# A change to a kernel

A Trainium2 kernel in raw Bass. Each change is traced through the code before it is run; then its result is given, and at the end why.

## The inputs

The reference program's inputs, by name, type and shape:

~~~text
L0_attn_inp: float32 [8, 512, 128]
L0_attn_W_logA: float32 [16, 1, 8]
L0_attn_b_logA: float32 [16, 1]
L0_attn_W_XBC: float32 [16, 136, 8]
L0_attn_b_XBC: float32 [16, 136]
L0_attn_W_gate: float32 [16, 8, 8]
L0_attn_b_gate: float32 [16, 8]
L0_attn_W_out: float32 [128, 128]
L0_attn_b_out: float32 [128]
L0_ffn_wqkv: float32 [2, 128, 1536]
L0_ffn_q_scale: float32 [2, 64]
L0_ffn_k_scale: float32 [2, 64]
L0_ffn_wo: float32 [2, 512, 128]
L0_ffn_ln_g: float32 [2, 128]
L0_ffn_ln_b: float32 [2, 128]
L0_ffn_w1: float32 [2, 128, 682]
L0_ffn_b1: float32 [2, 682]
L0_ffn_w2: float32 [2, 341, 128]
L0_ffn_b2: float32 [2, 128]
~~~

## The kernel

This version passes the check below. Parts that the changes do not touch are left out, as marked.

~~~python
from contextlib import ExitStack
import concourse.bass as bass
from concourse import mybir
F32 = mybir.dt.float32
BF16 = mybir.dt.bfloat16
F32R = mybir.dt.float32r
ALU = mybir.AluOpType
ACT = mybir.ActivationFunctionType
AX = mybir.AxisListType
NB, T, D = 8, 512, 128
P = 128
NT = T // P
MH, CH, NS = 16, D // 16, 64
PAIRS = MH // 2
HQ = 4
XW = 160
PARTS = 80
EPS = 1e-5
HEADS, DH, WIN, DEPTH = 8, 64, 64, 2
HID = D * 4 * 2 // 3
F_QKV, F_O, F_1 = 0, 1536, 2048
F_2 = F_1 + 2 * HID
F_N = F_2 + 3 * P
FADE_N = (NT - 2) * D
OUT_AT, TURN_AT, TURN1_AT, LOG_A_AT = 2, 7, 8, 10
GATE_AT = 6
C_ID, C_CAUSAL, C_MASK, C_MASK0, C_CENTRE, C_NAT, C_OWN, C_HEADS = 0, 128, 256, 384, 512, 640, 768, 1024
C_SCAN = C_HEADS + 2 * MH
C_TAB = C_SCAN + T
C_SEL = C_TAB + 4 * NT * 64
C_N = C_SEL + MH * P
W_B, W_C, W_G, W_LA = 0, 1024, 2048, 2176
W_SPLIT = W_LA + MH
W_X, W_O, W_BB, W_BC, W_BG, W_BLA = (W_SPLIT + n for n in (0, 128, 256, 264, 272, 273))
W_N = W_BLA + 1
def mixer_phase(nc, x, wm, rows, consts, X1, XT, cst, loads, loaded):
    with ExitStack() as ctx:
        def sb(name, shape, dt=F32):
            return ctx.enter_context(nc.sbuf_tensor(name, shape, dt))
        def sem(name):
            return ctx.enter_context(nc.semaphore(name))
# ... lines 42 to 71 left out
        BT = sb("m_BT", [P, PAIRS, T])
        sel_f = BT[:, :, :].rearrange("p a t -> p (a t)")[:, 0:MH * P]
        CT = sb("m_CT", [P, PAIRS, T])
        w_whole = CT[:, :, :].rearrange("p a t -> p (a t)")[:, 0:W_SPLIT]
        decay = sb("m_decay", [P, 4, T])
        AG = sb("m_AG", [P, 4, T])
# ... lines 78 to 86 left out
        psP = [ctx.enter_context(nc.psum_tensor(f"m_ring{i}", [P, 512], F32)) for i in range(2)]
        psD = [ctx.enter_context(nc.psum_tensor(f"m_diff{i}", [P, 512], F32)) for i in range(2)]
        psG = [ctx.enter_context(nc.psum_tensor(f"m_G{i}", [P, 512], F32)) for i in range(2)]
        psY = ctx.enter_context(nc.psum_tensor("m_Y", [P, 512], F32))
        psI = ctx.enter_context(nc.psum_tensor("m_I", [P, 512], F32))
# ... lines 92 to 104 left out
        def counted(name, n):
            return name, sem("m_" + name), n
# ... lines 107 to 123 left out
        def has(eng, c, s, k=None):
            _, semaphore, n = c
            assert k is None or k > -n
            eng.wait_ge(semaphore, (s + 1) * n + (n if k is None else k))
# ... lines 128 to 132 left out
        def ring_wait_free(eng, name, s):
            b, u = place[name]
            before, k = read_by[held[b][u - 1]]
            has(eng, before, s, k if u else k - before[2])
            return ring_banks[b]
        def ring_wait_full(eng, name, s):
            b, u = place[name]
            eng.wait_ge(ring_full[b], (s + 1) * uses[b] + u + 1)
            return ring_banks[b]
        def filled(mm, name):
            mm.then_inc(ring_full[place[name][0]], 1)
# ... lines 144 to 151 left out
        def credit(eng, who):
            for _, semaphore, n in producers[who]:
                eng.sem_inc(semaphore, n)
        def over_sequences(eng, first, body, last):
            first()
            body(0, False, True)
            with eng.Fori(1, NB - 1) as s:
                body(s, True, True)
            body(NB - 1, True, False)
            last()
        block = ctx.enter_context(nc.Block())
        @block.sync
        def _(sp):
            sp.dma_start(X1[:, 0:NT, :], x[0].rearrange("(t p) d -> p t d", p=P)).then_inc(s_x, 16)
            sp.dma_start(cst[:, :], consts[:, 0:C_TAB]).then_inc(s_const, 16)
            sp.dma_start(w_whole, wm[:, 0:W_SPLIT]).then_inc(s_w, 16)
            sp.dma_start(w_rest[:, :], wm[:, W_SPLIT:]).then_inc(s_w, 16)
            sp.dma_start(sel_f, consts[:, C_SEL:C_N]).then_inc(s_sel, 16)
            sp.dma_start(bias_o[:, :], rows[1:2, :].broadcast_to([P, D])).then_inc(s_bias, 16)
            sp.dma_start(bias_x[:, :], rows[0:1, :].broadcast_to([P, D])).then_inc(s_bias, 16)
            for s in range(1, NB):
                sp.wait_ge(s_x, 16 * s)
                sp.dma_start(X1[:, s * NT:(s + 1) * NT, :],
                             x[s].rearrange("(t p) d -> p t d", p=P)).then_inc(s_x, 16)
            for to, source in loads:
                sp.dma_start(to, source).then_inc(loaded, 16)
# ... lines 178 to 183 left out
            def product(out, at, n):
                for i, (wp, xp) in enumerate(((0, 0), (0, 1), (1, 0))):
                    mm = pe.matmul(out, w_parts[wp][:, at:at + n], xnT_parts[xp][:, :], start=(i == 0), stop=(i == 2))
                return mm
            def turn_norm(n, s):
                has(pe, norm_done[n]["xn"], s)
                for t in range(NT):
                    mm = pe.transpose(psI[:, t * P:(t + 1) * P], xn[n][:, t, :], ident)
                mm.then_inc((xT_full, x1T_full)[n][1], 1)
            def turn_first(s):
                has(pe, xT2_done, s - 1, 0)
                has(pe, la_done, s - 1)
                turn_norm(0, s)
            def log_a_of(s):
                has(pe, xnT_rest_done, s)
                pe.wait_ge(s_w, 32)
                pe.wait_ge(split_done, 2)
                product(psI[0:MH, :], W_LA, MH).then_inc(la_full[1], 1)
            def project_out(s):
                has(pe, mix_done, s)
                for t in range(NT):
                    mm = pe.matmul(psI[:, t * P:(t + 1) * P], y_gated[:, t * P:(t + 1) * P], w_rest[:, W_O - W_SPLIT:W_O - W_SPLIT + D],
                                   start=True, stop=True)
                mm.then_inc(o_full[1], 1)
            def turn_second(s):
                has(pe, x1_done, s)
                turn_norm(1, s)
            def intra(h, s):
                g, j = h // HQ, h % HQ
                has(pe, ag_done, s, h + 1)
                if h == 0:
                    has(pe, xs_done, s)
                    has(pe, mix_done, s, 0)
                for c in range(NT):
                    mm = pe.matmul(psY[32 * g:32 * g + 32, c * P:(c + 1) * P],
                                   x_spread[:, c * HQ + g, 32 * j:32 * j + 32], AG[:, h % 4, c * P:(c + 1) * P],
                                   start=(j == 0 and c == 0), stop=(j == HQ - 1), skip_group_check=True)
                mm.then_inc(y_full[1], 1)
# ... lines 222 to 256 left out
            def first():
                turn_first(0)
                log_a_of(0)
# ... lines 260 to 324 left out
            def last():
                intra(MH - 1, NB - 1)
                project_out(NB - 1)
                turn_second(NB - 1)
            over_sequences(pe, first, body, last)
        @block.scalar
        def _(act):
            credit(act, "act")
            def squares(s):
                done = norm_done[0]
                has(act, done["centred"], s)
                has(act, done["ve"], s, -1)
                act.activation(csq[0][:, :, :], centred[0][:, :, :], ACT.Square).then_inc(done["csq"][1], 1)
            def xnT_of(s):
                has(act, xT_full, s)
                act.activation(xnT_parts[0][:, :], psI[:, :], ACT.Copy).then_inc(xnT_done[1], 1)
                act.activation(xnT[:, :], psI[:, :], ACT.Copy).then_inc(xnT_done[1], 1)
            def log_a_of(s):
                has(act, la_full, s)
                has(act, cum_done, s, 0)
                act.activation(log_a[:, :], psI[0:MH, :], ACT.Identity,
                               bias=w_rest[0:MH, W_BLA - W_SPLIT:W_BLA - W_SPLIT + 1]).then_inc(la_done[1], 1)
            def second_norm(s):
                has(act, x1T_full, s)
                act.activation(XT[:, bass.ds(s * T, T)], psI[:, :], ACT.Copy).then_inc(xT2_done[1], 1)
            def first():
                squares(0)
# ... lines 352 to 406 left out
            def last():
                second_norm(NB - 1)
            over_sequences(act, first, body, last)
        @block.gpsimd
        def _(pool):
            credit(pool, "pool")
            pool.memset(half_neg[:, :], -0.5).then_inc(zeroed, 1)
            pool.memset(cum_parts[:, :], 0.0).then_inc(zeroed, 1)
            pool.memset(x_spread[:, :, :], 0.0).then_inc(zeroed, 1)
            pool.wait_ge(zeroed, 3)
            def inverse_root(n, s):
                has(pool, norm_done[n]["ve"], s)
                pool.tensor_tensor(rstd[n][:, :], var_eps[n][:, :], half_neg[:, :],
                                   ALU.pow).then_inc(norm_done[n]["rstd"][1], 1)
            def body(s, before, after):
                if before:
                    inverse_root(1, s - 1)
                pool.wait_ge(s_x, (s + 1) * 16)
                pool.wait_ge(s_bias, 32)
                has(pool, x1_done, s, 0)
                pool.tensor_tensor(x_plus[:, :].rearrange("p (t d) -> p t d", d=D), X1[:, bass.ds(s * NT, NT), :],
                                   bias_o[:, :].unsqueeze(1).broadcast_to([P, NT, D]), ALU.add).then_inc(plus_done[1], 1)
                if after:
                    inverse_root(0, s + 1)
            over_sequences(pool, lambda: inverse_root(0, 0), body, lambda: inverse_root(1, NB - 1))
        @block.vector
        def _(dve):
            credit(dve, "dve")
            def norm(n, s, step):
                done = norm_done[n]
                tiles = X1[:, bass.ds(s * NT, NT), :]
                def spread(v):
                    return v.unsqueeze(2).broadcast_to([P, NT, D])
# ... lines 440 to 444 left out
                elif step == 1:
# ... lines 446 to 448 left out
                    dve.tensor_tensor(centred[n][:, :, :], tiles, spread(mean[n][:, :]),
                                      ALU.subtract).then_inc(done["centred"][1], 1)
                elif step == 2:
                    has(dve, done["csq"], s)
# ... lines 453 to 461 left out
            def rest_of_xnT(s):
                has(dve, xnT_done, s)
                has(dve, gate_done, s - 1)
                dve.tensor_tensor(xnT_parts[1][:, :], psI[:, :], xnT_parts[0][:, :].bitcast(F32),
                                  ALU.subtract).then_inc(xnT_rest_done[1], 1)
            def cumulate(s):
                has(dve, part_done, s, 0)
                has(dve, rest_done, s, 0)
                has(dve, la_done, s)
                dve.tensor_tensor_scan(cum[:, :], cst[0:MH, C_SCAN:C_SCAN + T], log_a[:, :], 0.0, ALU.mult,
                                       ALU.add).then_inc(cum_done[1], 1)
# ... lines 473 to 485 left out
            def add_output(s):
                has(dve, plus_done, s)
                has(dve, o_full, s)
                dve.tensor_tensor(X1[:, bass.ds(s * NT, NT), :], psI[:, :].rearrange("p (t d) -> p t d", d=D),
                                  x_plus[:, :].rearrange("p (t d) -> p t d", d=D), ALU.add).then_inc(x1_done[1], 1)
                has(dve, x1_done, s)
                for step in range(4):
                    norm(1, s, step)
                    if step == 1:
                        has(dve, norm_done[1]["centred"], s)
                        dve.tensor_tensor(csq[1][:, :, :], centred[1][:, :, :], centred[1][:, :, :],
                                          ALU.mult).then_inc(norm_done[1]["csq"][1], 1)
# ... lines 498 to 524 left out
            def first():
                dve.wait_ge(s_x, 16)
                for step in range(4):
                    norm(0, 0, step)
                dve.wait_ge(split_done, 1)
                dve.tensor_tensor(w_parts[1][:, :], w_whole, w_parts[0][:, :].bitcast(F32),
                                  ALU.subtract).then_inc(split_done, 1)
                rest_of_xnT(0)
                dve.wait_ge(s_const, 16)
                cumulate(0)
                dve.wait_ge(zeroed, 3)
                dve.wait_ge(s_bias, 32)
            def body(s, before, after):
# ... lines 538 to 548 left out
                has(dve, part_done, s, 1)
                dve.tensor_tensor(rest1[:, :], cum[:, :], cum_parts[0:MH, :], ALU.subtract).then_inc(rest_done[1], 1)
                if before:
                    combine(s - 1, 1)
# ... lines 553 to 555 left out
                has(dve, part_done, s, 2)
                dve.tensor_tensor(rest2[:, :], rest1[:, :], part2[:, :], ALU.subtract).then_inc(rest_done[1], 1)
                has(dve, rest_done, s, 2)
                dve.tensor_copy(cum_parts[64:64 + MH, :], rest2[:, :]).then_inc(part_done[1], 1)
# ... lines 560 to 580 left out
            def last():
                combine(NB - 1, 0)
                combine(NB - 1, 1)
                add_output(NB - 1)
            over_sequences(dve, first, body, last)
def layers_phase(nc, wf, consts, X1, XT, given, out):
    with ExitStack() as ctx:
        def sb(name, shape, dt=F32):
            return ctx.enter_context(nc.sbuf_tensor(name, shape, dt))
        def ps(name):
            return ctx.enter_context(nc.psum_tensor(name, [P, 512], F32))
        def sem(name):
            return ctx.enter_context(nc.semaphore(name))
# ... lines 594 to 601 left out
        w1s_parts = [sb(f"f_w1s_part{i}", [P, DEPTH, 2 * HID], F32R) for i in range(2)]
        hT_parts = [sb(f"f_hT_part{i}", [P, T], F32R) for i in range(2)]
        h2n_parts = [sb(f"f_h2n_part{i}", [P, T], F32R) for i in range(2)]
        b1s = sb("f_b1s", [P, DEPTH, 6])
# ... lines 606 to 621 left out
        PT = sb("f_PT", [P, 8, P])
# ... lines 623 to 628 left out
        var_eps = sb("f_var_eps", [P, NT])
        rstd = sb("f_rstd", [P, NT])
        one_dth = sb("f_one_dth", [P, 1])
        h2n = sb("f_h2n", [P, T])
        y_last = sb("f_y_last", [P, T])
        hid = sb("f_hid", [P, 3, T])
        ps0, ps1, ps2, psF, psE, psO, psU, psW = (ps(f"f_bank{i}") for i in range(8))
        psS, psV = (psE, psO), (psU, psW)
        ident, centring = cst[:, C_ID:C_ID + P], cst[:, C_CENTRE:C_CENTRE + P]
        masks = [cst[:, m:m + P] for m in (C_MASK0, C_MASK)]
        def counted(name, n):
            return sem("f_" + name), n
        s_setup, tab_loaded, w_loaded = sem("f_s_setup"), sem("f_tab_loaded"), sem("f_w_loaded")
        wqkv_done, w1s_done = sem("f_wqkv_done"), sem("f_w1s_done")
        b1_full, b1_done, tab_done = sem("f_b1_full"), sem("f_b1_done"), sem("f_tab_done")
        hT_done, hT_rest_done = counted("hT_done", 1), counted("hT_rest_done", 1)
        q_full, k_full, v_full = counted("q_full", 4), counted("k_full", 4), counted("v_full", 4)
        shift_done = [counted(f"shift_done{u}", 32 if u < NT - 1 else 16) for u in range(NT)]
        sq_done, qk_done, v_done = counted("sq_done", 8), counted("qk_done", 8), counted("v_done", 4)
        ssq_done, cos_done, sin_done = counted("ssq_done", 12), counted("cos_done", 8), counted("sin_done", 8)
        rnorm_done, rot_done, unit_done = counted("rnorm_done", 4), counted("rot_done", 8), counted("unit_done", 4)
        tq_full, tk_full = counted("tq_full", 4), counted("tk_full", 4)
        tq_done, tk_done = counted("tq_done", 4), counted("tk_done", 4)
        sim_full = counted("sim_full", 8)
        masked_done, top_done, less_done = counted("masked_done", 8), counted("top_done", 8), counted("less_done", 8)
        probs_done = counted("probs_done", 8)
        pt_full, pt_done = counted("pt_full", 8), counted("pt_done", 8)
        pv_full, rden_done, o_done = counted("pv_full", 8), counted("rden_done", 8), counted("o_done", 8)
        ot_full, ot_done = counted("ot_full", 4), counted("ot_done", 4)
        f_full = counted("f_full", 12)
        x2_done, h2_done, h2c_done, h2sq_done = (counted(n, 1) for n in ("x2_done", "h2_done", "h2c_done", "h2sq_done"))
        ve_done, rstd_done, h2n_done, h2n_first_done, h2n_rest_done = (
            counted(n, 1) for n in ("ve_done", "rstd_done", "h2n_done", "h2n_first_done", "h2n_rest_done"))
        gelu_done, hid_done = counted("gelu_done", 3), counted("hid_done", 3)
        y_done, out_done, s_out = counted("y_done", 1), counted("out_done", 1), sem("f_s_out")
        f_order = {"wo": (x2_done, 1), "centre": (h2sq_done, 1), "var": (ve_done, 1), "rstd": (h2n_done, 1),
                   "g0": (gelu_done, 1), "g1": (gelu_done, 2), "g2": (gelu_done, 3),
                   "a0": (hid_done, 1), "a1": (hid_done, 2), "a2": (hid_done, 3), "y": (y_done, 1),
                   "out": (out_done, 1)}
        names = list(f_order)
        producers = {
            "pe": [q_full, k_full, v_full, tq_full, tk_full, sim_full, pt_full, pv_full, ot_full, f_full],
            "act": [hT_done, h2n_first_done, sq_done, qk_done, v_done, tq_done, tk_done, probs_done, pt_done, ot_done, h2_done,
                    h2c_done, h2sq_done, gelu_done],
            "dve": [hT_rest_done, h2n_rest_done, ssq_done, cos_done, sin_done, masked_done, top_done, less_done, rden_done, o_done, x2_done,
                    ve_done, h2n_done, hid_done, y_done, out_done],
            "pool": [rnorm_done, rot_done, unit_done, rstd_done],
            "sp": shift_done,
        }
        def credit(eng, who):
            for semaphore, n in producers[who]:
                eng.sem_inc(semaphore, n)
        def has(eng, c, G, k=None):
            l, s = G
            assert k is None or k > -c[1]
            eng.wait_ge(c[0], (l * NB + s + 1) * c[1] + (c[1] if k is None else k))
        def f_bank(eng, name, G):
            i = names.index(name)
            before, k = f_order[names[i - 1]]
            has(eng, before, G, k if i else k - before[1])
            return psF
        def f_wait(eng, name, G):
            has(eng, f_full, G, names.index(name) + 1)
            return psF
        def place(l, n):
            return divmod(l * NB + n, NB) if 0 <= l * NB + n < DEPTH * NB else None
        def tile_back(l, s, t, back):
            ds, at = divmod(t - back, NT)
            G = place(l, s + ds) if isinstance(s, int) else (l, s + ds)
            return G and (G, at)
        def seq_back(l, s, back):
            return place(l, s - back) if isinstance(s, int) else (l, s - back)
        slots = {(2, 3): ("wo", 1), (2, 4): ("centre", 1), (3, 2): ("var", 1), (3, 3): ("rstd", 1),
                 (0, 2): ("g0", 2), (0, 3): ("g1", 2), (0, 4): ("g2", 2),
                 (1, 1): ("a0", 2), (1, 2): ("a1", 2), (1, 3): ("a2", 2), (2, 1): ("y", 2), (2, 2): ("out", 2)}
        def f_slot(l, s, t, n, do):
            if (t, n) in slots:
                name, back = slots[t, n]
                G = seq_back(l, s, back)
                if G:
                    do(name, G)
        def over_layers(eng, body, after=lambda l, s: None):
            for l in range(DEPTH):
                for s in (0, 1):
                    body(l, s)
                    after(l, s)
                with eng.Fori(2, NB - 1) as s:
                    body(l, s)
                body(l, NB - 1)
            for s in (NB, NB + 1):
                body(DEPTH - 1, s)
        def rows_of(c):
            return min(P, HID - c * P)
        block = ctx.enter_context(nc.Block())
        @block.sync
        def _(sp):
            sp.dma_start(tab[:, :, :, :].rearrange("p a t d -> p (a t d)"), consts[:, C_TAB:C_SEL]).then_inc(tab_loaded, 16)
            for l in range(1, DEPTH):
                sp.dma_start(w[l][:, :], wf[l]).then_inc(w_loaded, 16)
            credit(sp, "sp")
            def body(l, s):
                for t in range(NT):
                    now = tile_back(l, s, t, 0)
                    if now:
                        G, u = now
                        has(sp, v_done, G, u + 1)
                        has(sp, pv_full, G, 2 * u - 6)
                        sp.dma_start(V_prev[WIN:P, u, :, :], V_here[0:WIN, u, :, :]).then_inc(shift_done[u][0], 16)
                        if u < NT - 1:
                            has(sp, pv_full, G, 2 * u - 4)
                            sp.dma_start(V_prev[0:WIN, u + 1, :, :], V_here[WIN:P, u, :, :]).then_inc(shift_done[u][0], 16)
                G = seq_back(l, s, 2)
                if G and G[0] == DEPTH - 1:
                    has(sp, out_done, G)
                    sp.dma_start(out[bass.ds(G[1], 1)].rearrange("a (t p) d -> p (a t) d", p=P),
                                 X1[:, bass.ds(G[1] * NT, NT), :]).then_inc(s_out, 16)
            over_layers(sp, body)
            sp.wait_ge(s_out, 16 * NB)
        @block.tensor
        def _(pe):
# ... lines 749 to 751 left out
            def first_bias(l):
                for c in range(6):
                    r, at = rows_of(c % 3), F_1 + (c // 3) * HID + (c % 3) * P
                    mm = pe.matmul(psF[0:r, c:c + 1], w[l][:, at:at + r], vec[:, l, 7:8], start=True, stop=True)
                mm.then_inc(b1_full, 1)
            first_bias(0)
            def after(l, s):
                if s == 1 and l + 1 < DEPTH:
                    pe.wait_ge(w_loaded, 16 * (DEPTH - 1))
                    has(pe, h2n_done, (l, 0))
                    first_bias(l + 1)
            def product(out, stationary, moving):
                for i, (a, b) in enumerate(((0, 0), (0, 1), (1, 0))):
                    mm = pe.matmul(out, stationary(a), moving(b), start=(i == 0), stop=(i == 2))
                return mm
            def half(name, G):
                bank = f_bank(pe, name, G)
                if name == "wo":
                    has(pe, ot_done, G)
                    pe.wait_ge(b1_done, 2 * (G[0] + 1))
                    for p in range(4):
                        mm = pe.matmul(bank[:, :], w[G[0]][:, F_O + p * P:F_O + (p + 1) * P], oT[:, p, :], start=(p == 0),
                                       stop=(p == 3))
                elif name == "centre":
                    has(pe, h2_done, G)
                    mm = pe.matmul(bank[:, :], centring, h2T[:, :], start=True, stop=True)
                elif name == "var":
                    has(pe, h2sq_done, G)
                    for t in range(NT):
                        mm = pe.matmul(bank[:, t:t + 1], h2sq[:, t * P:(t + 1) * P], one_dth[:, :], start=True, stop=True)
                elif name == "rstd":
                    has(pe, rstd_done, G)
                    for t in range(NT):
                        mm = pe.matmul(bank[:, t * P:(t + 1) * P], rstd[:, t:t + 1].broadcast_to([P, P]), ident,
                                       start=True, stop=True)
                elif name == "out":
                    if G[0] < DEPTH - 1:
                        pe.sem_inc(f_full[0], 1)
                        return
                    for t in range(NT):
                        mm = pe.transpose(bank[:, t * P:(t + 1) * P], y_last[:, t * P:(t + 1) * P], ident)
                elif name == "y":
                    has(pe, hid_done, G)
                    for c in range(3):
                        r = rows_of(c)
                        mm = pe.matmul(bank[:, :], w[G[0]][0:r, F_2 + c * P:F_2 + (c + 1) * P], hid[0:r, c, :],
                                       start=(c == 0), stop=(c == 2))
                else:
                    has(pe, h2n_rest_done, G)
                    if name == "g0":
                        pe.wait_ge(w1s_done, 3 * (G[0] + 1))
                        pe.wait_ge(b1_done, 2 * min(DEPTH, G[0] + 2))
                    c = int(name[1])
                    r, at = rows_of(c), (HID if name[0] == "g" else 0) + c * P
                    mm = product(bank[0:r, :], lambda a: w1s_parts[a][:, G[0], at:at + r], lambda b: h2n_parts[b][:, :])
                mm.then_inc(f_full[0], 1)
            def body(l, s):
                for t in range(NT):
                    now, b1, b2, b3 = (tile_back(l, s, t, k) for k in range(4))
                    if now:
                        G, u = now
                        has(pe, hT_rest_done, G)
                        if u == 0:
                            pe.wait_ge(wqkv_done, 2 * (G[0] + 1))
                        def project(out, at):
                            return product(out, lambda a: hT_parts[a][:, u * P:(u + 1) * P],
                                           lambda b: wqkv_parts[b][:, G[0], at:at + 512])
                        if not b2:
# ... lines 820 to 852 left out
                    if b3:
                        G, u = b3
                        has(pe, o_done, G, 2 * u + 2)
                        if now:
                            has(pe, qk_done, G, 2 * (u + 3) + 2)
                        else:
# ... lines 859 to 862 left out
                    if b2:
                        G, u = b2
                        has(pe, shift_done[u], G)
                        for e in range(2):
                            has(pe, pt_done, G, 2 * u + e + 1)
                            has(pe, o_done, G, 2 * u + e - 1)
                            for p in range(4):
                                for win, V in enumerate((V_prev, V_here)):
# ... lines 871 to 893 left out
        def _(act):
            credit(act, "act")
            act.wait_ge(s_setup, 9)
            def shifted(dst, G, done):
                act.activation(dst[0:64, :], XT[0:64, bass.ds(G[1] * T, T)], ACT.Copy)
                act.activation(dst[64:P, 1:T], XT[64:P, bass.ds(G[1] * T, T - 1)],
                               ACT.Copy).then_inc(done[0], 1)
            def tokens_of(G):
                if G[0]:
                    has(act, y_done, (G[0] - 1, G[1]))
                shifted(hT_parts[0], G, hT_done)
            def first_part_wqkv(l):
                if l:
                    act.wait_ge(w_loaded, 16 * (DEPTH - 1))
                act.activation(wqkv_parts[0][:, l, :], w[l][:, 0:F_O], ACT.Copy).then_inc(wqkv_done, 1)
            def first_part_w1(l):
                if l:
                    act.wait_ge(w1s_done, 3 * l)
                act.activation(w1s[:, :], w[l][:, F_1:F_1 + 2 * HID], ACT.Copy, scale=vec[:, l, 6:7]).then_inc(w1s_done, 1)
                act.wait_ge(w1s_done, l * 3 + 1)
                act.activation(w1s_parts[0][:, l, :], w1s[:, :], ACT.Copy).then_inc(w1s_done, 1)
# ... lines 915 to 917 left out
            def after(l, s):
                if (l, s) == (0, 0):
                    first_part_w1(0)
                elif s == 1 and l + 1 < DEPTH:
                    first_part_wqkv(l + 1)
                    first_part_w1(l + 1)
            def half(name, G):
                if name == "wo":
                    has(act, x2_done, G)
                    shifted(h2T, G, h2_done)
                elif name == "centre":
                    bank = f_wait(act, name, G)
                    has(act, h2n_done, G, 0)
                    act.activation(h2c[:, :], bank[:, :], ACT.Copy).then_inc(h2c_done[0], 1)
                    act.activation(h2sq[:, :], bank[:, :], ACT.Square).then_inc(h2sq_done[0], 1)
                elif name == "rstd":
                    has(act, h2n_done, G)
                    has(act, hid_done, G, 0)
                    act.activation(h2n_parts[0][:, :], h2n[:, :], ACT.Copy).then_inc(h2n_first_done[0], 1)
                elif name[0] == "g":
                    bank, c = f_wait(act, name, G), int(name[1])
                    r = rows_of(c)
                    has(act, hid_done, G, 0)
                    act.activation(hid[0:r, c, :], bank[0:r, :], ACT.Gelu, bias=b1s[0:r, G[0], 3 + c:4 + c]).then_inc(gelu_done[0], 1)
            def body(l, s):
                for t in range(NT):
                    now, b1, b2, b3 = (tile_back(l, s, t, k) for k in range(4))
                    if now:
                        G, u = now
                        def take(half_of, bank, full):
                            has(act, full, G, u + 1)
                            has(act, ssq_done, G, 3 * u - 1 - half_of)
                            act.activation(sq[:, half_of, :], bank[:, :], ACT.Square).then_inc(sq_done[0], 1)
                            has(act, sin_done, G, 2 * u - half_of)
                            act.activation(qk[:, half_of, :], bank[:, :], ACT.Copy).then_inc(qk_done[0], 1)
                        take(1, ps0, k_full)
# ... lines 954 to 957 left out
                    if b2:
                        for e in range(2):
                            h = slice(e * 4, e * 4 + 4)
                            has(act, less_done, b2[0], 2 * b2[1] + e + 1)
                            has(act, pt_full, b2[0], 2 * b2[1] + e - 1)
                            act.activation(probs[:, h, :], masked[:, h, :], ACT.Exp).then_inc(probs_done[0], 1)
                    f_slot(l, s, t, 1, half)
                    if now:
                        take(0, ps2, q_full)
                    if b2:
# ... lines 968 to 974 left out
                    if b1:
# ... lines 976 to 981 left out
                        act.activation(kT[:, :, WIN + u * P:WIN + (u + 1) * P], ps1[:, :].rearrange("p (a b) -> p a b", a=4),
                                       ACT.Copy).then_inc(tk_done[0], 1)
                    if t == NT - 1 and seq_back(l, s, -1):
                        tokens_of(seq_back(l, s, -1))
                    if b3:
                        G, u = b3
                        has(act, ot_full, G, u + 1)
                        act.activation(oT[:, :, u * P:(u + 1) * P], ps2[:, :].rearrange("p (a b) -> p a b", a=4),
                                       ACT.Copy).then_inc(ot_done[0], 1)
                    f_slot(l, s, t, 3, half)
                    f_slot(l, s, t, 4, half)
            over_layers(act, body, after)
        @block.gpsimd
        def _(pool):
            credit(pool, "pool")
            for n, (part, value) in enumerate((
                    (half_neg[:, :], -0.5), (one_dth[:, :], 1 / D), (hT_parts[0][64:P, 0:1].bitcast(F32), 0.0), (hT_parts[1][64:P, 0:1].bitcast(F32), 0.0), (h2T[64:P, 0:1], 0.0), (kT[:, :, 0:WIN], 0.0),
                    (V_prev[0:WIN, 0, :, 0:DH], 0.0), (V_prev[0:WIN, 0, :, DH:DH + 1], 1.0),
                    (V_here[:, :, :, DH:DH + 1], 1.0))):
                pool.memset(part, value).then_inc(s_setup, 1)
                pool.wait_ge(s_setup, n + 1)
            def half(name, G):
                if name == "var":
                    has(pool, ve_done, G)
                    has(pool, h2n_done, G, 0)
                    pool.tensor_tensor(rstd[:, :], var_eps[:, :], half_neg[:, 0:NT], ALU.pow).then_inc(rstd_done[0], 1)
            def body(l, s):
                for t in range(NT):
                    now = tile_back(l, s, t, 0)
                    if not now:
                        f_slot(l, s, t, 2, half)
                    else:
                        G, u = now
                        for n, i in ((1, 1), (2, 0)):
                            if n == 2:
                                f_slot(l, s, t, 2, half)
                            part = slice(i * 512, (i + 1) * 512)
                            has(pool, sin_done, G, 2 * u + n)
                            has(pool, tk_full, G, u)
                            pool.tensor_tensor(qk_n[:, part], by_cos[:, part], by_sin[:, part],
                                               ALU.add).then_inc(rot_done[0], 1)
                        has(pool, ssq_done, G, 3 * u + 3)
                        has(pool, unit_done, G, u)
                        pool.tensor_tensor(rnorm[:, :], ssq_c[:, :], half_neg[:, :], ALU.pow).then_inc(rnorm_done[0], 1)
                        has(pool, rot_done, G, 2 * u + 2)
                        has(pool, rnorm_done, G, u + 1)
                        heads = qk_n[:, :].rearrange("p (h d) -> p h d", d=DH)
                        pool.tensor_tensor(heads, heads, rnorm[:, :].unsqueeze(2).broadcast_to([P, 2 * HEADS, DH]),
                                           ALU.mult).then_inc(unit_done[0], 1)
            over_layers(pool, body)
        @block.vector
        def _(dve):
            credit(dve, "dve")
            dve.wait_ge(loaded, loads)
            dve.wait_ge(s_setup, 9)
            def rest_of_wqkv(l):
                dve.wait_ge(wqkv_done, 2 * l + 1)
                dve.tensor_tensor(wqkv_parts[1][:, l, :], w[l][:, 0:F_O], wqkv_parts[0][:, l, :].bitcast(F32),
                                  ALU.subtract).then_inc(wqkv_done, 1)
            def rest_of_w1(l):
                dve.wait_ge(w1s_done, 3 * l + 2)
                dve.tensor_tensor(w1s_parts[1][:, l, :], w1s[:, :], w1s_parts[0][:, l, :].bitcast(F32),
                                  ALU.subtract).then_inc(w1s_done, 1)
            def tables(l):
                for i in range(2):
                    scale = scales[:, l, i:i + 1, :].broadcast_to([P, NT, DH])
                    dve.tensor_tensor(cos_t[:, l, :, i, :], tab[:, 2 * i, :, :], scale, ALU.mult).then_inc(tab_done, 1)
                    for a, b in ((0, 32), (32, 0)):
                        dve.tensor_tensor(sin_t[:, l, :, i, a:a + 32], tab[:, 2 * i + 1, :, a:a + 32],
                                          scale[:, :, b:b + 32], ALU.mult).then_inc(tab_done, 1)
            def rest_of_hT(G):
                has(dve, hT_done, G)
                if G[0]:
                    has(dve, y_done, (G[0] - 1, G[1]))
                dve.tensor_tensor(hT_parts[1][0:64, :], XT[0:64, bass.ds(G[1] * T, T)],
                                  hT_parts[0][0:64, :].bitcast(F32), ALU.subtract)
                dve.tensor_tensor(hT_parts[1][64:P, 1:T], XT[64:P, bass.ds(G[1] * T, T - 1)],
                                  hT_parts[0][64:P, 1:T].bitcast(F32), ALU.subtract).then_inc(hT_rest_done[0], 1)
            def first_bias(l):
                dve.wait_ge(b1_full, l + 1)
                r = rows_of(2)
                b1 = vec[:, l, 0:6].rearrange("p (a c) -> p a c", c=3)
                b1_to = b1s[:, l, :].rearrange("p (a c) -> p a c", c=3)
                b1_ps = psF[:, 0:6].rearrange("p (a c) -> p a c", a=2, c=3)
                dve.tensor_tensor(b1_to[:, :, 0:2], b1_ps[:, :, 0:2], b1[:, :, 0:2], ALU.add).then_inc(b1_done, 1)
                dve.tensor_tensor(b1_to[0:r, :, 2:3], b1_ps[0:r, :, 2:3], b1[0:r, :, 2:3], ALU.add).then_inc(b1_done, 1)
            rest_of_hT((0, 0))
            rest_of_wqkv(0)
            dve.wait_ge(tab_loaded, 16)
            tables(0)
            first_bias(0)
            def after(l, s):
                if (l, s) == (0, 0):
                    rest_of_w1(0)
                elif s == 1 and l + 1 < DEPTH:
                    rest_of_wqkv(l + 1)
                    rest_of_w1(l + 1)
                    first_bias(l + 1)
                    tables(l + 1)
            def cols(G):
                return bass.ds(G[1] * T, T)
            def half(name, G):
                if name == "wo":
                    bank = f_wait(dve, name, G)
                    x = XT[:, cols(G)]
                    dve.tensor_tensor(x, bank[:, :], x, ALU.add).then_inc(x2_done[0], 1)
                elif name == "var":
                    bank = f_wait(dve, name, G)
                    dve.tensor_scalar(var_eps[:, :], bank[:, 0:NT], EPS, None, ALU.add).then_inc(ve_done[0], 1)
                elif name == "rstd":
                    bank = f_wait(dve, name, G)
                    has(dve, h2c_done, G)
                    dve.tensor_tensor(h2n[:, :], bank[:, :], h2c[:, :], ALU.mult).then_inc(h2n_done[0], 1)
                elif name[0] == "a":
                    bank, c = f_wait(dve, name, G), int(name[1])
                    r = rows_of(c)
                    dve.scalar_tensor_tensor(out=hid[0:r, c, :], in0=bank[0:r, :], scalar=b1s[0:r, G[0], c:c + 1],
                                             in1=hid[0:r, c, :], op0=ALU.add, op1=ALU.mult).then_inc(hid_done[0], 1)
                elif name == "y":
                    bank = f_wait(dve, name, G)
                    x = XT[:, cols(G)]
                    has(dve, x2_done, G)
                    to = x if G[0] < DEPTH - 1 else y_last[:, :]
                    dve.scalar_tensor_tensor(out=to, in0=bank[:, :], scalar=vec[:, G[0], 8:9], in1=x, op0=ALU.add,
                                             op1=ALU.add).then_inc(y_done[0], 1)
                elif name == "out":
                    if G[0] < DEPTH - 1:
                        dve.sem_inc(out_done[0], 1)
                        return
                    bank = f_wait(dve, name, G)
                    x = X1[:, bass.ds(G[1] * NT, NT), :]
                    dve.tensor_tensor(x, bank[:, :].rearrange("p (t d) -> p t d", d=D), x, ALU.add).then_inc(out_done[0], 1)
            def body(l, s):
                for t in range(NT):
                    now, b1, b2, _ = (tile_back(l, s, t, k) for k in range(4))
                    def by_tables(i, n):
                        G, u = now
                        x = qk[:, i, :].rearrange("p (h d) -> p h d", d=DH)
                        c = by_cos[:, i * 512:(i + 1) * 512].rearrange("p (h d) -> p h d", d=DH)
                        sn = by_sin[:, i * 512:(i + 1) * 512].rearrange("p (h d) -> p h d", d=DH)
                        tabs = sin_t[:, G[0], u, i, :].unsqueeze(1).broadcast_to([P, HEADS, DH])
                        has(dve, qk_done, G, 2 * u + n)
                        has(dve, rot_done, G, 2 * u + n - 2)
                        dve.tensor_tensor(c, x, cos_t[:, G[0], u, i, :].unsqueeze(1).broadcast_to([P, HEADS, DH]),
                                          ALU.mult).then_inc(cos_done[0], 1)
                        if n == 2:
                            f_slot(l, s, t, 2, half)
                        dve.tensor_tensor(sn[:, :, 0:32], x[:, :, 32:64], tabs[:, :, 0:32], ALU.mult)
                        dve.tensor_tensor(sn[:, :, 32:64], x[:, :, 0:32], tabs[:, :, 32:64],
                                          ALU.mult).then_inc(sin_done[0], 1)
                        has(dve, sq_done, G, 2 * u + n)
                        has(dve, ssq_done, G, 3 * u)
                        dve.tensor_reduce(ssq[:, i * HEADS:(i + 1) * HEADS], sq[:, i, :].rearrange("p (h d) -> p h d", d=DH),
                                          AX.X, ALU.add).then_inc(ssq_done[0], 1)
                    if now:
                        if now[1] == 0:
                            dve.wait_ge(tab_done, 6 * (now[0][0] + 1))
                        by_tables(1, 1)
                    f_slot(l, s, t, 1, half)
                    if now:
                        by_tables(0, 2)
                        G, u = now
                        has(dve, ssq_done, G, 3 * u + 2)
                        has(dve, rnorm_done, G, u)
                        dve.tensor_scalar(ssq_c[:, :], ssq[:, :], 1e-24, None, ALU.max).then_inc(ssq_done[0], 1)
                    else:
                        f_slot(l, s, t, 2, half)
                    if b2:
                        G, u = b2
                        has(dve, ot_full, G, u)
                        for e in range(2):
                            has(dve, pv_full, G, 2 * u + e + 1)
                            pv = psV[e][:, 0:4 * (DH + 1)].rearrange("p (a d) -> p a d", d=DH + 1)
                            dve.reciprocal(rden[:, e * 4:e * 4 + 4], pv[:, :, DH]).then_inc(rden_done[0], 1)
                        for e in range(2):
                            has(dve, rden_done, G, 2 * u + e + 1)
                            pv = psV[e][:, 0:4 * (DH + 1)].rearrange("p (a d) -> p a d", d=DH + 1)
                            dve.tensor_tensor(o_tok[:, :].rearrange("p (a e d) -> p a e d", e=2, d=DH)[:, :, e, :],
                                              pv[:, :, 0:DH], rden[:, e * 4:e * 4 + 4].unsqueeze(2).broadcast_to([P, 4, DH]),
                                              ALU.mult).then_inc(o_done[0], 1)
                    f_slot(l, s, t, 3, half)
                    if t == NT - 1 and seq_back(l, s, -1):
                        rest_of_hT(seq_back(l, s, -1))
                    if b1:
                        G, u = b1
                        for e in range(2):
                            h = slice(e * 4, e * 4 + 4)
                            has(dve, probs_done, G, 2 * u + e - 1)
                            has(dve, sim_full, G, 2 * u + e + 1)
                            dve.tensor_tensor(masked[:, h, :], psS[e][:, :].rearrange("p (a b) -> p a b", a=4),
                                              masks[min(u, 1)].unsqueeze(1).broadcast_to([P, 4, P]),
                                              ALU.add).then_inc(masked_done[0], 1)
                            has(dve, masked_done, G, 2 * u + e + 1)
                            dve.tensor_reduce(top[:, h], masked[:, h, :], AX.X, ALU.max).then_inc(top_done[0], 1)
                            has(dve, top_done, G, 2 * u + e + 1)
                            dve.tensor_tensor(masked[:, h, :], masked[:, h, :], top[:, h].unsqueeze(2).broadcast_to([P, 4, P]),
                                              ALU.subtract).then_inc(less_done[0], 1)
                    f_slot(l, s, t, 4, half)
                    if t == NT - 1 and seq_back(l, s, 1):
                        G = seq_back(l, s, 1)
                        has(dve, h2n_first_done, G)
                        dve.tensor_tensor(h2n_parts[1][:, :], h2n[:, :], h2n_parts[0][:, :].bitcast(F32),
                                          ALU.subtract).then_inc(h2n_rest_done[0], 1)
            over_layers(dve, body, after)
def program(nc, x, wm, rows, wf, vecs, qk_scales, consts, out):
    with ExitStack() as top:
        def sb(name, shape):
            return top.enter_context(nc.sbuf_tensor(name, shape, F32))
        X1, XT = sb("X1", [P, NB * NT, D]), sb("XT", [P, NB * T])
        cst = sb("const", [P, C_TAB])
        w0, vec = sb("f_w0", [P, F_N]), sb("f_vec", [P, DEPTH, 9])
        scales = sb("f_scales", [P, DEPTH, 2, DH])
        loaded = top.enter_context(nc.semaphore("f_loaded"))
# ... lines 1195 to 1199 left out
        given = cst, w0, vec, scales, loaded, 16 * len(loads)
        mixer_phase(nc, x, wm, rows, consts, X1, XT, cst, loads, loaded)
        layers_phase(nc, wf, consts, X1, XT, given, out)
def constants():
    import numpy as np
# ... lines 1205 to 1240 left out
def kernel(**inputs):
# ... lines 1242 to 1280 left out
    args = [nc.dram_tensor(k, v.shape, mybir.dt.from_np(v.dtype), kind="ExternalInput").ap() for k, v in arrays.items()]
    out = nc.dram_tensor("out", (NB, T, D), F32, kind="ExternalOutput").ap()
# ... lines 1283 to 1286 left out
~~~

## The check

Each version is built for the chip and then run in the instruction-level simulator with its race detector on. The run must end, and the outputs must be finite and agree with the reference within bounds. A version can fail by a data race, a semaphore race, a deadlock, NaN or inf, wrong values, a read of memory that it has not written, or a refusal by the build. The simulator fills memory that was never written with NaN and refuses most reads of bytes that still belong to an earlier tile. The race detector takes semaphore waits and drains, with what follows from them, as order. Queue order serves between TensorE's matmuls and transposes, except in the row-tile case below; on another engine it does not order a compute instruction's write after an earlier compute instruction's read, whatever the distance. It also counts as data races, when nothing orders them, two engines on one PSUM bank and 32-partition quadrant, reads included; two matmuls from different row tiles of one tiling mode into one bank and quadrant; and two Pool instructions in which different Q7 cores both read or both write the same 16 partitions, the cores being counted from each operand's start partition. A wait on an engine's compute instruction covers its earlier compute instructions. Most reads of SBUF or PSUM bytes last written under another tensor's name are refused, padding included.

## Change 1, to the kernel above

~~~diff
--- before.py
+++ after.py
@@ -641,7 +641,7 @@
         s_setup, tab_loaded, w_loaded = sem("f_s_setup"), sem("f_tab_loaded"), sem("f_w_loaded")
         wqkv_done, w1s_done = sem("f_wqkv_done"), sem("f_w1s_done")
         b1_full, b1_done, tab_done = sem("f_b1_full"), sem("f_b1_done"), sem("f_tab_done")
-        hT_done, hT_rest_done = counted("hT_done", 1), counted("hT_rest_done", 1)
+        hT_done, hT_rest_done = counted("hT_done", 1), counted("hT_rest_done", 2)
         q_full, k_full, v_full = counted("q_full", 4), counted("k_full", 4), counted("v_full", 4)
         shift_done = [counted(f"shift_done{u}", 32 if u < NT - 1 else 16) for u in range(NT)]
         sq_done, qk_done, v_done = counted("sq_done", 8), counted("qk_done", 8), counted("v_done", 4)
@@ -670,9 +670,9 @@
             "pe": [q_full, k_full, v_full, tq_full, tk_full, sim_full, pt_full, pv_full, ot_full, f_full],
             "act": [hT_done, h2n_first_done, sq_done, qk_done, v_done, tq_done, tk_done, probs_done, pt_done, ot_done, h2_done,
                     h2c_done, h2sq_done, gelu_done],
-            "dve": [hT_rest_done, h2n_rest_done, ssq_done, cos_done, sin_done, masked_done, top_done, less_done, rden_done, o_done, x2_done,
+            "dve": [h2n_rest_done, ssq_done, cos_done, sin_done, masked_done, top_done, less_done, rden_done, o_done, x2_done,
                     ve_done, h2n_done, hid_done, y_done, out_done],
-            "pool": [rnorm_done, rot_done, unit_done, rstd_done],
+            "pool": [hT_rest_done, rnorm_done, rot_done, unit_done, rstd_done],
             "sp": shift_done,
         }
         def credit(eng, who):
@@ -1000,6 +1000,16 @@
                     (V_here[:, :, :, DH:DH + 1], 1.0))):
                 pool.memset(part, value).then_inc(s_setup, 1)
                 pool.wait_ge(s_setup, n + 1)
+            def rest_of_hT(G):
+                has(pool, hT_done, G)
+                if G[0]:
+                    has(pool, y_done, (G[0] - 1, G[1]))
+                pool.tensor_tensor(hT_parts[1][0:64, :], XT[0:64, bass.ds(G[1] * T, T)],
+                                  hT_parts[0][0:64, :].bitcast(F32), ALU.subtract).then_inc(hT_rest_done[0], 1)
+                has(pool, hT_rest_done, G, 1)
+                pool.tensor_tensor(hT_parts[1][64:P, 1:T], XT[64:P, bass.ds(G[1] * T, T - 1)],
+                                  hT_parts[0][64:P, 1:T].bitcast(F32), ALU.subtract).then_inc(hT_rest_done[0], 1)
+                has(pool, hT_rest_done, G)
             def half(name, G):
                 if name == "var":
                     has(pool, ve_done, G)
@@ -1028,6 +1038,11 @@
                         heads = qk_n[:, :].rearrange("p (h d) -> p h d", d=DH)
                         pool.tensor_tensor(heads, heads, rnorm[:, :].unsqueeze(2).broadcast_to([P, 2 * HEADS, DH]),
                                            ALU.mult).then_inc(unit_done[0], 1)
+                    if t == NT - 1 and seq_back(l, s, -1):
+                        if now:
+                            has(pool, unit_done, now[0], now[1] + 1)
+                        rest_of_hT(seq_back(l, s, -1))
+            rest_of_hT((0, 0))
             over_layers(pool, body)
         @block.vector
         def _(dve):
@@ -1049,14 +1064,6 @@
                     for a, b in ((0, 32), (32, 0)):
                         dve.tensor_tensor(sin_t[:, l, :, i, a:a + 32], tab[:, 2 * i + 1, :, a:a + 32],
                                           scale[:, :, b:b + 32], ALU.mult).then_inc(tab_done, 1)
-            def rest_of_hT(G):
-                has(dve, hT_done, G)
-                if G[0]:
-                    has(dve, y_done, (G[0] - 1, G[1]))
-                dve.tensor_tensor(hT_parts[1][0:64, :], XT[0:64, bass.ds(G[1] * T, T)],
-                                  hT_parts[0][0:64, :].bitcast(F32), ALU.subtract)
-                dve.tensor_tensor(hT_parts[1][64:P, 1:T], XT[64:P, bass.ds(G[1] * T, T - 1)],
-                                  hT_parts[0][64:P, 1:T].bitcast(F32), ALU.subtract).then_inc(hT_rest_done[0], 1)
             def first_bias(l):
                 dve.wait_ge(b1_full, l + 1)
                 r = rows_of(2)
@@ -1065,7 +1072,6 @@
                 b1_ps = psF[:, 0:6].rearrange("p (a c) -> p a c", a=2, c=3)
                 dve.tensor_tensor(b1_to[:, :, 0:2], b1_ps[:, :, 0:2], b1[:, :, 0:2], ALU.add).then_inc(b1_done, 1)
                 dve.tensor_tensor(b1_to[0:r, :, 2:3], b1_ps[0:r, :, 2:3], b1[0:r, :, 2:3], ALU.add).then_inc(b1_done, 1)
-            rest_of_hT((0, 0))
             rest_of_wqkv(0)
             dve.wait_ge(tab_loaded, 16)
             tables(0)
@@ -1160,8 +1166,6 @@
                                               pv[:, :, 0:DH], rden[:, e * 4:e * 4 + 4].unsqueeze(2).broadcast_to([P, 4, DH]),
                                               ALU.mult).then_inc(o_done[0], 1)
                     f_slot(l, s, t, 3, half)
-                    if t == NT - 1 and seq_back(l, s, -1):
-                        rest_of_hT(seq_back(l, s, -1))
                     if b1:
                         G, u = b1
                         for e in range(2):
~~~

### Trace

1. The diff, hunk by hunk.
 - `hT_rest_done` becomes `counted("hT_rest_done", 2)`, so its count per sequence goes from 1 to 2.
 - In `producers`, `hT_rest_done` moves from "dve" to "pool", and with it the credit.
 - Pool gains `rest_of_hT`: two tensor_tensor subtracts. They read XT and `hT_parts[0]`, write `hT_parts[1]`, and each is followed by a wait.
 - The Pool `body` gains a call at `t == NT - 1` behind a `unit_done` wait, plus one call for (0, 0) before the loops.
 - DVE loses the function, its first call, and the call between `f_slot(..., 3, ...)` and the b1 block. The DVE waits on `hT_done` and `y_done` go with it.

2. Semaphore arithmetic. The Pool credit adds 2. For layer-sequence index i = l*8+s, the level before its work is 2+2i. After the first subtract it is 2i+3, and `has(pool, hT_rest_done, G, 1)` asks for (i+1)*2+1 = 2i+3. After the second it is 2i+4, and the default k asks for (i+1)*2+2 = 2i+4. At i=0 the values are 3 and 4, at i=5 they are 13 and 14, at i=15 they are 33 and 34. The visible PE wait `has(pe, hT_rest_done, G)` uses the default k, so it asks for 2i+4, both halves. The assert k > -2 holds. Only Pool increments this semaphore.

3. Number of calls. (0,0) comes once before the loops. In `body`, s=0 gives (l,1), s=1 gives (l,2), the `Fori` s=2..6 gives (l,3)..(l,7), and s=7 of layer 0 gives `place(0, 8)` = (1,0). At layer 1, s=7, `place` gives None, and the trips s=8 and 9 give None too. That makes 16 calls in order, matching PE's 16 sequences. `now` is present wherever the call is made.

4. Does Pool read `hT_parts[0]` after ACT wrote it? `has(pool, hT_done, G)` waits for the increment on ACT's second `shifted` instruction, which covers the first. The mixer's XT writes were read by that same ACT instruction. For layer 1, `has(pool, y_done, (G[0]-1, G[1]))` orders DVE's in-place `y` write of XT. The y of (0,7) is done at layer 1, s=1 (slot (2,1), back 2), and is needed at layer 1, s=6.

5. Can Pool overwrite `hT_parts[1]` while PE still reads it for sequence s? The last matmul of `product` reads `hT_parts[1]` as stationary. ACT's `take(1, ps0, k_full)` and `take(0, ps2, q_full)` wait for tile 3's K and Q before `tokens_of`. The V consumer lies in left-out lines. ACT itself overwrites `hT_parts[0]` there, which the V product reads too, so its ordering need is the same. `v_done` is listed as ACT's, so its V copy is on the ACT queue. Pool's wait on `hT_done` inherits what ACT had waited for.

6. Do later overwrites of Pool's inputs stay ordered? ACT rewrites `hT_parts[0]` after `q_full` of tile 3. PE issued that product after `has(pe, hT_rest_done, G)`, which includes both Pool subtracts. DVE's `wo` write of XT for G waits on `f_full`. PE's `wo` comes after its wait for `hT_rest_done` of G on the same queue, so Pool's reads lie before it.

7. Q7 cores. The second subtract starts at partition 64, so by the check's counting core 0 works on 64-79, while a full-height Pool instruction has core 4 there. The Trainium skill's GPSIMD page warns that consecutive Pool instructions are no barrier between cores. Before: the last neighbour is the `unit_done` multiply, and `has(pool, unit_done, now[0], now[1] + 1)` with u=3 asks for k=4, its own increment. That covers the earlier rot, rnorm and `var` pow in slot (3,2). Between: the wait for 2i+3. After: the wait for 2i+4 before the next tile's adds. At startup every memset is followed by `wait_ge(s_setup, n + 1)`. All four neighbourhoods are fenced.

8. Column 0 of partitions 64-127 of `hT_parts[1]` is still Pool's memset, under the same name. The second subtract writes columns 1:T only, from XT columns 0..510 of the sequence: 511 on each side. The memset precedes PE through the Pool wait chain.

9. Does the new Pool wait close a cycle? Pool at s, t=3 waits for ACT's `tokens_of` of s+1. ACT before that needs tile 3's K/Q products, `sin_done` and `ssq_done` from DVE, `less_done` of tile 1, and tile 2's transposes, which need `unit_done` of tile 2. Pool has issued that and also tile 3's. DVE's `rnorm_done` need at tile 3 is k=3, already given. The `var` pow precedes the call. ACT's `rstd` half comes after `tokens_of`. Nothing ACT visibly needs lies behind Pool's wait. At startup ACT needs `s_setup` 9, given before Pool waits. The (0,0) `tokens_of` call is in left-out lines and was already required by DVE.

10. What did DVE lose with the waits? After the removed place come the tile 2 mask operations. `masked` is rewritten after `probs_done` k=2u+e-1: 3 at e=0, 4 at e=1, exactly tile 1's Exp for that half. `sim_full` guards the banks. `top` is rewritten after `masked_done`, whose instruction follows the earlier subtract that read `top`. Then `h2n_first_done` guards the rest of h2n.

11. The lost DVE wait on `y_done`: `wo` in layer 1 reads and writes XT after DVE's own y write. The order now runs y_done, Pool, `hT_rest_done`, PE, `f_full`, DVE. At the next t=0 `by_tables` has its own `qk_done`, `rot_done`, `sq_done` and `ssq_done` waits. At startup, `rest_of_wqkv(0)` waits on `wqkv_done`, and `loaded` is still awaited. `rden` is rewritten after `pv_full`, whose PE work waited on `o_done` k=2u+e-1. None of these leaned on the removed lines.

12. Legality. All Pool operands are SBUF, two inputs of 64 partitions with matching starts (0 or 64). Pool already takes `bass.ds` register offsets on X1 in the mixer. The output is F32R with F32 inputs. Pool's memsets of that buffer go through `.bitcast(F32)`, but here the F32R output keeps the rounding of the part for the matmul. Whether Pool's tensor_tensor accepts an F32R output is not stated by the Trainium skill. This remains an open risk of build refusal. The arithmetic is the same subtract, so the values should match DVE's.

13. Weighing. No ordering fault or cycle was found. The riskiest new access is the subtract starting at partition 64 beside full-height Pool work, closed by `has(pool, unit_done, now[0], now[1] + 1)` before it and `has(pool, hT_rest_done, G)` after it. What remains uncertain is the F32R output on Pool and the left-out V lines. The forecast is a pass.

Verdict before the run: it passes the check (chance of passing: 85 in 100).

### Result

The version passed the check.

## Why change 1 passed

A near version failed with a data race:

~~~text
RaceCondition: Serialization hazard (Pool instruction with Q7 core 4 reading SBUF partitions 64-79 then Pool instruction with Q7 core 0 reading SBUF partitions 64-79): the earlier instruction is Pool instruction #59 and engine Pool is only synchronized with Pool instructions through #58 when the current instruction issues; two Q7 cores both reading, or both writing, the same 16 SBUF partitions at the same time can corrupt data and hang the Pool engine (seen on trn2 hardware). Make the Pool engine wait for the earlier instruction's completion before it issues the current one.
Earlier instruction:
[cut]
~~~

From that version to this one:

~~~diff
--- before.py
+++ after.py
@@ -642,5 +642,5 @@
         wqkv_done, w1s_done = sem("f_wqkv_done"), sem("f_w1s_done")
         b1_full, b1_done, tab_done = sem("f_b1_full"), sem("f_b1_done"), sem("f_tab_done")
-        hT_done, hT_rest_done = counted("hT_done", 1), counted("hT_rest_done", 1)
+        hT_done, hT_rest_done = counted("hT_done", 1), counted("hT_rest_done", 2)
         q_full, k_full, v_full = counted("q_full", 4), counted("k_full", 4), counted("v_full", 4)
         shift_done = [counted(f"shift_done{u}", 32 if u < NT - 1 else 16) for u in range(NT)]
@@ -1006,7 +1006,9 @@
                     has(pool, y_done, (G[0] - 1, G[1]))
                 pool.tensor_tensor(hT_parts[1][0:64, :], XT[0:64, bass.ds(G[1] * T, T)],
-                                  hT_parts[0][0:64, :].bitcast(F32), ALU.subtract)
+                                  hT_parts[0][0:64, :].bitcast(F32), ALU.subtract).then_inc(hT_rest_done[0], 1)
+                has(pool, hT_rest_done, G, 1)
                 pool.tensor_tensor(hT_parts[1][64:P, 1:T], XT[64:P, bass.ds(G[1] * T, T - 1)],
                                   hT_parts[0][64:P, 1:T].bitcast(F32), ALU.subtract).then_inc(hT_rest_done[0], 1)
+                has(pool, hT_rest_done, G)
             def half(name, G):
                 if name == "var":
@@ -1038,4 +1040,6 @@
                                            ALU.mult).then_inc(unit_done[0], 1)
                     if t == NT - 1 and seq_back(l, s, -1):
+                        if now:
+                            has(pool, unit_done, now[0], now[1] + 1)
                         rest_of_hT(seq_back(l, s, -1))
             rest_of_hT((0, 0))
~~~

The rule comes from the check and the message: two Pool instructions in which different Q7 cores both read, or both write, the same 16 partitions need a completion wait or an explicit drain between them. Cores count from the operand's start partition. The subtract on `hT_parts[1][64:P, 1:T]` starts at 64, so core 0 serves 64-79. The full-height multiply into `heads` has core 4 there.

The near version's message reports this pair: core 4 reading 64-79, then core 0 reading 64-79, with Pool synchronized only through #58 while the earlier instruction is #59. The message does not name the lines. Instruction #59 is likely the `unit_done` multiply, and the later one the second subtract. In the near version only `hT_done` and `y_done` waits stood there, and neither proves that multiply complete.

This version adds `has(pool, unit_done, now[0], now[1] + 1)` before the call. It also adds `has(pool, hT_rest_done, G, 1)` between the subtracts, which covers earlier Pool work too, so either closes the reported direction. The final `has(pool, hT_rest_done, G)` directly fences the reverse, core 0 and then core 4 in the next tile. The next add's `sin_done` wait already orders that too, through PE's `hT_rest_done` wait, so this fence looks redundant (no separate run shows it). The count of 2 makes the values consistent: 2i before, plus the credit of 2, then 2i+3 and 2i+4.

The trace in hindsight. The forecast was right. Step 7 decided it: it found core 0 against core 4 on 64-79 and the fences before, between and after. Recounted, step 2's values (3 and 4, 13 and 14, 33 and 34), step 3's 16 calls and step 10's 3 and 4 hold. Step 5 rested partly on left-out V lines, and step 9 on the unseen first `tokens_of` call. The result settles, for the builder and simulator, step 12's doubt over an F32R output on Pool, and finds no race in the left-out V path. Chip behaviour: not run.

To carry over. When work that starts at partition 64 moves onto Pool beside full-height Pool instructions, recount the Q7 cores from each operand's start and require on both sides a wait, direct or through other engines, or an explicit drain that proves the earlier Pool instruction complete. Recount the semaphore's total, credit and every waiter if an increment is added for that.
